# A change to a kernel

A Trainium2 kernel in raw Bass. Each change is traced through the code before it is run; then its result is given, and at the end why.

## The inputs

The reference program's inputs, by name, type and shape:

~~~text
x: float32 [1, 128, 256]
ctx_1024: float32 [1, 12544, 256]
mask_SxS2_ik0: int32 [128, 12544]
mask_BxSxS2_ff0: float32 [1, 128, 12544]
L0_xattn_W: float32 [256, 512]
L0_xattn_b: float32 [256]
L0_attn_ln_g: float32 [256]
L0_attn_ln_b: float32 [256]
L0_attn_W_qkv: float32 [256, 768]
L0_attn_b_qkv: float32 [768]
L0_attn_W_gate: float32 [256, 256]
L0_attn_b_gate: float32 [256]
L0_attn_W_proj: float32 [256, 256]
L0_attn_b_proj: float32 [256]
L0_ffn_Wg: float32 [8, 256]
L0_ffn_W1: float32 [8, 704, 256]
L0_ffn_W2: float32 [8, 704, 256]
L0_ffn_W3: float32 [8, 256, 704]
L1_xattn_w_sim: float32 [768]
L1_xattn_b_sim: float32 [1]
L1_xattn_W_qv: float32 [1024, 256]
L1_xattn_b_qv: float32 [256]
L1_attn_Wk: float32 [256, 256]
L1_attn_Wq: float32 [256, 256]
L1_attn_Wv: float32 [256, 256]
L1_attn_Wu: float32 [256, 256]
L1_attn_kln_w: float32 [16]
L1_attn_kln_b: float32 [16]
L1_attn_qln_w: float32 [16]
L1_attn_qln_b: float32 [16]
L1_ffn_ln_gamma: float32 [256]
L1_ffn_ln_beta: float32 [256]
L1_ffn_fc1_q: int32 [256, 1024]
L1_ffn_fc1_scales: float32 [2, 1024]
L1_ffn_fc1_bias: float32 [1024]
L1_ffn_fc2_q: int32 [1024, 256]
L1_ffn_fc2_scales: float32 [8, 256]
L1_ffn_fc2_bias: float32 [256]
L2_xattn_Wq: float32 [256, 256]
L2_xattn_bq: float32 [256]
L2_xattn_Wk: float32 [256, 256]
L2_xattn_bk: float32 [256]
L2_xattn_Wv: float32 [256, 256]
L2_xattn_bv: float32 [256]
L2_xattn_Wo: float32 [256, 256]
L2_xattn_bo: float32 [256]
L2_attn_Wq: float32 [256, 256]
L2_attn_Wk: float32 [256, 256]
L2_attn_Wv: float32 [256, 256]
L2_attn_Wo: float32 [256, 256]
L2_ffn_gate_w: float32 [8, 256]
L2_ffn_expert_bias: float32 [8]
L2_ffn_w_up: float32 [8, 1024, 256]
L2_ffn_w_down: float32 [8, 256, 1024]
L3_xattn_Wq: float32 [256, 256]
L3_xattn_Wk: float32 [256, 256]
L3_xattn_Wv: float32 [256, 256]
L3_xattn_Wo: float32 [256, 256]
L3_attn_q: float32 [256]
L3_attn_k: float32 [256]
L3_attn_log_decay: float32 [16]
L3_attn_norm_weight: float32 [256]
L3_attn_o_w: float32 [256, 256]
L3_ffn_gate_w: float32 [8, 256]
L3_ffn_wi_gate: float32 [8, 1024, 256]
L3_ffn_wi_up: float32 [8, 1024, 256]
L3_ffn_wo: float32 [8, 256, 1024]
~~~

## The kernel

This version passes the check below. Parts that the changes do not touch are left out, as marked.

~~~python
from contextlib import ExitStack
import numpy as np
import concourse.bass as bass
import concourse.mybir as mybir
F32 = mybir.dt.float32
F32R = mybir.dt.float32r
I32 = mybir.dt.int32
ALU = mybir.AluOpType
ACT = mybir.ActivationFunctionType
X = mybir.AxisListType.X
P = 128
D = 256
KD = D // P
H = 16
DH = D // H
# ... lines 16 to 22 stand in the diff
TC = CH // TK
TH = HC // TK
BANK = 512
E = 8
BIG = 3.0e38
MASKED = 1.0e30
# ... lines 29 to 31 left out
LAYERS = ["L0x", "L0a", "L0f", "L1x", "L1a", "L1f", "L2x", "L2a", "L2f", "L3x", "L3a", "L3f"]
FF = {"L0f": 704, "L2f": 1024, "L3f": 1024}
GATED = ("L0f", "L3f")
PACKS = {
# ... lines 36 to 38 left out
    "L1x": dict(w_qv=2048, w_sim=768, b_sim=1, b_out=256),
    "L1a": dict(qkv=1536, proj=512, ln_w=512, ln_b=512),
    "L1f": dict(ln_g=256, ln_b=256, b1=1024, b2=256),
    "L2x": dict(wq=512, wk=512, wv=512, proj=512, bq=256, bk=2, bv=256, b_out=256),
    "L2a": dict(qkv=1536, proj=512),
    "L2f": dict(gate=16, bias=8),
    "L3x": dict(wq=512, wk=512, wv=512, proj=512),
# ... lines 46 to 52 left out
def stage_lists(layers):
    lists = {e: [] for e in ("pe", "dve", "act", "pool")}
    def add(layer, **stages):
        for e, names in stages.items():
            lists[e] += [f"{layer}.{n}" for n in names]
    for layer in layers:
        add(layer, **(NORM if layer != "L3a" else {"dve": ["var", "xn"], "pool": ["rstd"]}))
        if layer == "L0x":
            add(layer, dve=["mean"], pe=["out"])
        elif layer == "L0a":
            add(layer, **NORM2)
            add(layer, pe=["gate_ps", "qkv_ps", "qkT_ps", *[f"A{b}" for b in range(4)], "num_ps"],
                dve=["g", "qk", "qblk", *[f"AT{b}" for b in range(4)]], act=["sig"])
            add(layer, **TAIL)
        elif layer == "L2a":
            add(layer, pe=["qkv_ps", "qkT_ps", *[f"A{b}" for b in range(4)], "num_ps"],
                dve=["neg", "qk", "qblk", *[f"AT{b}" for b in range(4)]], act=["elu"])
            add(layer, **TAIL)
        elif layer == "L1a":
            add(layer, pe=["qkv_ps", "qkT_ps", *[f"{n}{b}" for n in ("S", "turned") for b in range(4)], "num_ps"],
                dve=["var2", "qk", "kblk", *[f"sm{b}" for b in range(4)]],
                act=["std2", "p0", "p1", "pT0", "p2", "pT1", "p3", "pT2", "pT3"])
            add(layer, **TAIL)
        elif layer == "L3a":
            add(layer, pe=["num_ps"], dve=["V", "var2"], pool=["rstd2"])
            add(layer, **TAIL)
        elif layer == "L1x":
            add(layer, dve=["A", "AT", "max", "bat", "f", "fT"], pe=["AT_ps", "hc_ps", "fT_ps", "out"],
                pool=["gmax"], act=["bat"])
        elif layer == "L1f":
            add(layer, **NORM2)
            add(layer, pe=["z_ps", "yT_ps", "out"], dve=["w", "z", "yT"], act=["y"])
        elif layer in ("L2x", "L3x"):
            add(layer, pe=["q_ps", "qT_ps"], dve=["q", "q4"])
            if layer == "L3x":
                add(layer, dve=["abs", "onep", "ln", "decays"], act=["e", "ln1p", "decay"])
            add(layer, **TAIL)
# ... lines 90 to 93 left out
        elif layer == "L3f":
            add(layer, pe=["logit", "pos", "tokens", "back"], dve=["logit", "onehot", "slots", "tokens", "weighted"],
                act=["prob", "tokens", "back"])
        add(layer, dve=["end"])
    return lists
TB = CH // P
PAIRS = NC * NP
KEY_UNITS = CH // (HC // 2)
# ... lines 102 to 106 left out
KEPT = {"L2x": 2, "L3x": 0}
# ... lines 108 to 150 left out
def build(nc, a, layers=LAYERS):
    ctx = ExitStack()
    with ctx:
# ... lines 154 to 158 left out
        T2 = ctx.enter_context(nc.psum_tensor("T2", [P, 2, BANK], F32))
        O2 = ctx.enter_context(nc.psum_tensor("O2", [P, 2, BANK], F32))
        S4f = S4[:, :, :].rearrange("p b n -> p (b n)")
        x = sb("x", [P, D])
        xn = sb("xn", [P, D])
# ... lines 164 to 172 left out
        arena = sb("arena", [P, NK])
        ctx_in = sb("ctx_in", [P, 2, KD, HC])
        sc = sb("sc", [P, 3, CH])
        pT_at = nc.sbuf_base
        pT2 = sb("pT", [P, 2 * CH])
        pT = pT2[:, 0:4 * BANK].rearrange("p (b n) -> p b n", b=4)
# ... lines 179 to 181 left out
        wide = sb("wide", [P, NP * CH])
        fb = wide[:, 0:2 * 3 * KD * 1024].rearrange("p (b n) -> p b n", b=2)
        work_at = nc.sbuf_base
        work = sb("work", [P, 1536])
        small = sb("small", [P, 512])
# ... lines 187 to 202 left out
        mats3 = mats.rearrange("p (h n) -> p h n", h=H)
# ... lines 204 to 231 left out
        def pk(layer, name, k=None):
# ... lines 233 to 246 left out
        stats, mv, rstd, half = take(6), take(2), take(1), take(64)
        vsum, head_a, head_b, lam = take(32), take(32), take(32), take(16)
        n_half, n_best, l_new = take(16), [take(16), take(16)], [take(16), take(16)]
        alpha, l_sum, wts, wcur = take(16), take(16), take(8), take(2)
        maxes, sums, row, row_max = take(14), take(14), take(1), take(1)
        gmax, bat, rec, prob = take(1), take(1), take(1), take(8)
# ... lines 253 to 257 left out
        acc = work[:, 256:512]
        minus_half = sb("minus_half", [P, 2 * H])
        filled = sem("minus_half_filled")
        STAGES = stage_lists(layers)
        stages = {e: sem(f"{e}_stages") for e in STAGES}
        counted = {e: 0 for e in STAGES}
        def done(e, ins, name):
            assert STAGES[e][counted[e]] == name, (e, name, STAGES[e][counted[e]])
            counted[e] += 1
            ins.then_inc(stages[e], 1)
        def need(eng, e, name):
            eng.wait_ge(stages[e], STAGES[e].index(name) + 1)
# ... lines 270 to 275 left out
        def packed(eng, layer):
            eng.wait_ge(pack_in[LAYERS.index(layer) % 2], 16 * (layers.index(layer) // 2 + 1))
        L = {}
        def sems(layer, *names):
            L[layer] = {n: sem(f"{layer}_{n}") for n in names}
        for layer in layers:
            if layer == "L0x":
# ... lines 283 to 290 stand in the diff
                     "delta", "alpha", "acc_taken", "finished", "early_in", "early_ready", "early_taken",
                     "held_in")
            elif layer == "L1f":
                sems(layer, "q_in")
            elif layer == "L3f":
                sems(layer, *[f"{n}_in{b}" for n in ("up", "down") for b in range(4)], "g_ready", "act_done", "h_ready",
                     "t_ready", "t_dve", "t_act", "y_ready", "y_taken")
            elif layer in FF:
                sems(layer, "up_in0", "up_in1", "down_in0", "down_in1", "picked", "g_ready", "act_done", "h_ready", "t_ready", "t_dve", "t_act", "y_ready",
                     "y_taken")
        held = arena[:, HELD_AT:HELD_AT + len(HELD) * 2 * D].rearrange("p (u n) -> p u n", n=2 * D)
# ... lines 302 to 305 left out
        def _(sp):
            def load_pack(layer):
                n = layers.index(layer)
                if n >= 2:
                    need(sp, "dve", f"{layers[n - 2]}.end")
                w = sum(PACKS[layer].values())
                slot = LAYERS.index(layer) % 2
                sp.dma_start(packs[slot][:, 0:w], a[f"pack_{layer}"]).then_inc(pack_in[slot], 16)
# ... lines 314 to 343 left out
            def load_quantised(layer):
                for b in range(2):
                    sp.dma_start(fb[:, b, 0:2048].bitcast(I32), a[f"fc{b + 1}_q"]).then_inc(L[layer]["q_in"], 16)
                    sp.dma_start(fb[:, b, 2048:4096], a[f"fc{b + 1}_scales"]).then_inc(L[layer]["q_in"], 16)
            def load_early(of):
# ... lines 349 to 351 left out
                if of == "L3x":
                    sp.wait_ge(L["L2x"]["s_taken"], 4 * PAIRS)
                    load_early_weights(of, s["early_in"])
            for i, layer in enumerate(layers):
                prev = layers[i - 1] if i else None
                if layer == "L0x":
                    s = L[layer]
                    bufs = [ctx_in[:, :, :, :].rearrange("p h k n -> p (h k n)"),
                            sc[:, 0:2, :].rearrange("p a n -> p (a n)"), arena[:, 0:KD * CH]]
                    for c in range(NC):
                        for half, part in enumerate(("first", "second")):
# ... lines 363 to 370 left out
                    load_pack(layers[1])
                    sp.wait_ge(s["held_taken"], len(HELD))
                    sp.dma_start(held_out, held).then_inc(s["held_out"], 16)
                elif layer == "L1x":
                    s = L[layer]
                    def load_half(n, q):
                        if q < 2:
                            load_ctx(s[f"ctx_in{q}"], n, q)
                        else:
                            sp.dma_start(half_in(q), a["ctx_cols"][bass.ds(n, 1)].rearrange(
                                "a p k n -> p (a k) n")).then_inc(s[f"ctx_in{q}"], 16)
                    for q in range(4):
# ... lines 383 to 388 stand in the diff
                            load_half(4 * n + q, q)
# ... lines 390 to 404 stand in the diff
                    s = L[layer]
                    plan = PLANS[layer]
                    def load_mask(c):
                        dst = mask_in.bitcast(I32) if layer == "L2x" else mask_in
                        sp.dma_start(dst, a[f"mask_{layer}"][c]).then_inc(s["mask_in"], 16)
                    sp.wait_ge(s["early_ready"], VALUE_UNITS)
# ... lines 411 to 424 left out
                    if i + 1 < len(layers):
                        load_pack(layers[i + 1])
                    def load_keys(c, hf):
                        sp.wait_ge(s["t_dve"], plan.emptied(("K", c, hf, KEY_UNITS - 1)))
                        if c:
                            sp.wait_ge(s["s_ready"], 2 * (NP * (c - 1) + NP // 2 * (hf + 1)))
# ... lines 431 to 433 left out
                    def load_next_ctx(c, half):
                        if c + 1 >= NC:
                            return
                        sp.wait_ge(s["t_ready"], plan.at["K", c, 1, 2 * half + 1] + 1)
# ... lines 438 to 448 left out
                    if layer == "L2x":
                        sp.wait_ge(s["t_ready"], plan.at["K", NC - 1, 1, KEY_UNITS - 1] + 1)
                        load_early("L3x")
                    else:
                        need(sp, "pe", f"{layer}.q_ps")
                        sp.dma_start(packs[1][:, 0:sum(PACKS["L3f"].values())], a["pack_L3f"]).then_inc(pack_in[1], 16)
                        sp.wait_ge(s["s_ready"], 2 * (NP * (NC - 1) + NP // 2))
                        load_expert(0)
                        sp.wait_ge(s["s_ready"], 2 * PAIRS)
# ... lines 458 to 463 left out
                elif layer == "L3f":
# ... lines 465 to 472 left out
                elif layer in FF:
# ... lines 474 to 477 left out
                    with sp.Fori(1, E // 2) as n:
                        for b in range(2):
                            sp.wait_ge(s["g_ready"], 2 * per * n + per * (b - 1))
                            load_up(layer, 2 * n + b, b)
                            sp.wait_ge(s["y_ready"], 2 * n + (b - 1))
                            load_down(layer, 2 * n + b, b)
                if i + 1 < len(layers) and layers[i + 1] != "L3f" and (layers[i + 1] in FF or layers[i + 1] == "L1f"):
# ... lines 485 to 491 stand in the diff
            sp.wait_ge(stored, 16)
        @block.gpsimd
        def _(pool):
            def power(layer, stage, of, t, out):
                need(pool, "dve", f"{layer}.{of}")
# ... lines 497 to 499 left out
            for layer in layers:
# ... lines 501 to 507 left out
                elif layer == "L1x":
                    need(pool, "dve", f"{layer}.max")
                    done("pool", nc.gpsimd.partition_all_reduce(gmax, row_max, P, bass.bass_isa.ReduceOp.max),
                         f"{layer}.gmax")
        @block.tensor
        def _(pe):
            mm = nc.tensor.matmul
            def transposes(out, src, n, w=P):
                for t in range(n):
                    last = nc.tensor.transpose(out[0:w, t * P:(t + 1) * P], src[:, t * w:(t + 1) * w], ident)
                return last
# ... lines 519 to 522 left out
            def warm(bank, n):
                for _ in range(n):
                    mm(bank[:, 0:P], ident, ident, start=True, stop=True)
            def early(of, b, bank, free=0):
                s = L[of]
                if b == 0:
                    pe.wait_ge(s["early_in"], 48 if of == "L3x" else 32)
# ... lines 530 to 554 left out
            def tail(layer, wait):
# ... lines 556 to 559 left out
                else:
                    warm(S4[:, 0], wait)
                if layer == "L2a":
                    pe.wait_ge(L["L3x"]["early_taken"], 5)
# ... lines 564 to 566 left out
                if layer == "L2a":
                    pe.wait_ge(L["L3x"]["early_taken"], 6)
                done("pe", product(O2[:, 0, 0:D], oT, pk(layer, "proj", KD)), f"{layer}.out")
            def qkv(layer, src, wait):
                w = pk(layer, "qkv", KD)
                if layer == "L2a":
                    pe.wait_ge(L["L3x"]["early_taken"], 1)
# ... lines 574 to 580 left out
                warm(S4[:, 2], wait)
# ... lines 582 to 587 left out
            def cross(layer):
# ... lines 589 to 595 left out
                def key_unit(c, hf, nb):
# ... lines 597 to 603 left out
                    last.then_inc(s["t_ready"], 1)
                def value_unit(c, b):
# ... lines 606 to 613 left out
                    last.then_inc(s["t_ready"], 1)
                def scores(m, half):
# ... lines 616 to 618 left out
                    if m or half:
                        pe.wait_ge(s["s_taken"], 4 * m + 2 * half)
# ... lines 621 to 625 left out
                    last.then_inc(s["s_ready"], 1)
                def turn(m, g):
                    u = ("T", m, g)
                    if g == 0:
                        pe.wait_ge(s["p_ready"], 2 * m + 1)
                    if 4 * g < TB <= 4 * g + 3:
                        pe.wait_ge(s["p_ready"], 2 * m + 2)
                    bank_free(u)
                    for t in range(4):
                        i, b = divmod(4 * g + t, TB)
                        last = nc.tensor.transpose(ring(plan, u)[:, t * P:(t + 1) * P],
                                                   weights_of(2 * m + i)[:, b * P:(b + 1) * P], ident)
                    last.then_inc(s["t_ready"], 1)
                def multiply(m):
                    c, j = divmod(m, NP)
                    if j == 0:
                        if c == EARLY:
                            pe.wait_ge(s["early_taken"], VALUE_UNITS)
                        else:
                            if KEPT[layer]:
                                pe.wait_ge(s["held_in"], 16 * (HELD.index((c, 0)) // KEPT[layer] + 1))
                            pe.wait_ge(s["t_dve"], plan.emptied(("V", c, VALUE_UNITS - 1)))
                    if m % 2 == 0 and m:
                        pe.wait_ge(s["o_taken"], m // 2)
                    pe.wait_ge(s["t_dve"], plan.emptied(("T", m, 1)))
                    pe.wait_ge(s["t_act"], plan.emptied(("T", m, TURNS - 1)))
                    for t in range(2 * TB):
                        i, b = divmod(t, TB)
                        g = t % 4
                        at = (2 * (m % 2) + i) * P
                        last = mm(O2[32 * g:32 * g + 32, 1, at:at + P], vv[:, c % 2, b, j * 32:(j + 1) * 32],
                                  pT2[:, t * P:(t + 1) * P], start=(b < 4), stop=(b >= TB - 4))
                    last.then_inc(s["pv_done"], 1)
                def turn_quad(quad):
# ... lines 660 to 662 left out
                    transposes(ring(plan, u), o_sb, 4).then_inc(s["t_ready"], 1)
# ... lines 664 to 700 left out
            def dispatched(layer):
# ... lines 702 to 724 left out
                def turn(p):
                    pe.wait_ge(s["h_ready"], p + 1)
                    for j in range(2):
                        transposes(T2[:, j], hid[:, j * BANK:(j + 1) * BANK], 4).then_inc(s["t_ready"], 1)
                def down(p):
                    for i in range(2):
                        pe.wait_ge(s[f"down_in{(2 * p + i) % 4}"], 16 * (p // 2 + 1))
                    pe.wait_ge(s["t_dve"], p + 1)
                    pe.wait_ge(s["t_act"], p + 1)
# ... lines 734 to 757 left out
            def experts(layer):
# ... lines 759 to 762 left out
                def down(e, b, n):
                    w = fb[0:F // E, b, per * m:][:, 0:E * D].rearrange("p (t n) -> p t n", t=E)
                    pe.wait_ge(s[f"down_in{b}"], 16 * n + 16)
                    pe.wait_ge(s["t_dve"], e + 1)
                    pe.wait_ge(s["t_act"], e + 1)
# ... lines 768 to 770 left out
                def expert(e, b, n, first=False):
# ... lines 772 to 780 left out
                    for j in range(2):
                        last = transposes(T2[:, j], hid[:, j * F // 2:(j + 1) * F // 2], 4, F // E)
                        last.then_inc(s["t_ready"], 1)
# ... lines 784 to 790 left out
            for layer in layers:
                norm(layer)
                packed(pe, layer)
                if layer == "L0x":
# ... lines 795 to 801 left out
                    for u, (c, b) in enumerate(HELD):
                        first = bufs[c % 3].rearrange("p (h k n) -> p h k n", h=2, k=KD)[:, 0]
# ... lines 804 to 826 left out
                if layer in ("L0a", "L2a"):
# ... lines 828 to 834 left out
                    if layer == "L2a":
                        pe.wait_ge(L["L3x"]["early_taken"], 4)
# ... lines 837 to 843 left out
                elif layer == "L1a":
                    pe.wait_ge(L["L2x"]["early_taken"], 4)
# ... lines 846 to 871 left out
                elif layer == "L1f":
# ... lines 873 to 883 left out
                    pe.wait_ge(L["L2x"]["early_taken"], VALUE_UNITS)
# ... lines 885 to 894 left out
                elif layer in FF:
                    need(pe, "dve", f"{layer}.xT")
                    if layer == "L2f":
                        pe.wait_ge(L["L3x"]["early_taken"], VALUE_UNITS)
                    done("pe", product(O2[:, 0, 0:E], xT, pk(layer, "gate", KD)), f"{layer}.logit")
                    (dispatched if layer == "L3f" else experts)(layer)
                elif layer == "L1x":
                    s = L[layer]
                    warm(O2[:, 1], 9)
                    need(pe, "dve", f"{layer}.A")
                    done("pe", transposes(T2[:, 1], x2, KD), f"{layer}.AT_ps")
                    need(pe, "dve", f"{layer}.AT")
                    def sim(n, q, first=False):
                        pe.wait_ge(s[f"ctx_in{q}"], 16 * n + 16)
                        if q >= 2 or not first:
                            pe.wait_ge(s["s_taken"], 4 * n + (q - 1))
                        for n0, n1 in ((0, BANK), (BANK, HC)):
                            for k in range(KD):
                                last = mm(S4f[:, q % 2 * 2 * BANK + n0:q % 2 * 2 * BANK + n1], x2T[:, k, :],
                                          half_in(q)[:, k, n0:n1], start=(k == 0), stop=(k == KD - 1))
                        last.then_inc(s["s_ready"], 1)
                    for q in range(4):
                        sim(0, q, True)
                    with pe.Fori(1, NC // 2) as n:
                        for q in range(4):
# ... lines 920 to 960 stand in the diff
                    done("pe", transposes(S4[:, 1], arena[:, 512:768], 2), f"{layer}.fT_ps")
                    warm(T2[:, 0], 3)
                    need(pe, "dve", f"{layer}.fT")
                    w = pk(layer, "w_qv", 8)
                    fT = arena[:, 1024:1024 + 768].rearrange("p (k n) -> p k n", k=6)
                    for k in range(8):
                        last = mm(O2[:, 1, 0:D], xT[:, k, :] if k < 2 else fT[:, k - 2, :], w[:, k, :],
# ... lines 968 to 970 left out
        def _(act):
            def cross(layer):
                s = L[layer]
                plan = PLANS[layer]
                bias = pk(layer, "bk") if layer == "L2x" else None
                def key_unit(c, hf, nb):
                    u = ("K", c, hf, nb)
                    act.wait_ge(s["t_ready"], plan.at[u] + 1)
# ... lines 979 to 982 left out
                    dst = keys_hl[:, 0, nb * (HC // 2):(nb + 1) * (HC // 2)]
                    src = ring(plan, u)[:, 0:HC // 2]
# ... lines 985 to 989 left out
                def take_turned(m, g):
                    u = ("T", m, g)
                    act.wait_ge(s["t_ready"], plan.at[u] + 1)
                    if m:
                        act.wait_ge(s["pv_done"], m)
                    nc.scalar.activation(pT2[:, g * BANK:(g + 1) * BANK], ring(plan, u), ACT.Copy).then_inc(s["t_act"], 1)
                def take_quad(quad):
                    act.wait_ge(s["pv_done"], 2 * (quad + 1))
                    if quad:
                        act.wait_ge(s["t_ready"], plan.at["O", quad - 1] + 1)
                    nc.scalar.activation(o_sb[:, :], O2[:, 1, :], ACT.Copy).then_inc(s["o_taken"], 1)
                def soften(n):
                    c, h = divmod(n, H)
                    act.wait_ge(s["s_taken"], 4 * (n // 2) + 3 + n % 2)
                    nc.scalar.activation(weights_of(n), weights_of(n), ACT.Exp, bias=n_best[c % 2][:, h:h + 1],
                                         scale=-1.0, accum_out=l_new[c % 2][:, h:h + 1]).then_inc(s["p_ready"], 1)
# ... lines 1006 to 1030 left out
                for m in range(PAIRS):
# ... lines 1032 to 1043 left out
                    if m % NP == NP - 2:
                        act.wait_ge(s["delta"], m // NP + 1)
                        nc.scalar.activation(alpha, alpha, ACT.Exp).then_inc(s["alpha"], 1)
# ... lines 1047 to 1049 left out
            def dispatched(layer):
# ... lines 1051 to 1053 left out
                for p in range(E // 2):
# ... lines 1055 to 1060 left out
                    act.wait_ge(s["t_ready"], 2 * p + 2)
                    nc.scalar.activation(hidT[:, 4:8, :].rearrange("p t n -> p (t n)"), T2[:, 1], ACT.Copy) \
                        .then_inc(s["t_act"], 1)
            def experts(layer):
# ... lines 1065 to 1068 left out
                def expert(e):
# ... lines 1070 to 1072 left out
                    act.wait_ge(s["t_ready"], 2 * e + 2)
                    nc.scalar.activation(hidT[0:F // E, 4:8, :].rearrange("p t n -> p (t n)"), T2[0:F // E, 1, :],
                                         ACT.Copy).then_inc(s["t_act"], 1)
# ... lines 1076 to 1078 left out
            def take_early(of, b, bank):
                s = L[of]
                act.wait_ge(s["early_ready"], b + 1)
                nc.scalar.activation(vv[:, EARLY % 2, 2 * b:2 * b + 2, :].rearrange("p t n -> p (t n)"), bank,
                                     ACT.Copy).then_inc(s["early_taken"], 1)
            for layer in layers:
                if layer == "L0x":
# ... lines 1086 to 1088 left out
                    for c in range(NC):
                        act.wait_ge(s[f"second_in{c % 3}"], 16 * (c // 3 + 1))
                        half = bufs[c % 3].rearrange("p (h k n) -> p h k n", h=2, k=KD)[:, 1]
                        for k in range(KD):
                            nc.scalar.activation(half[:, k], half[:, k], ACT.Copy,
                                                 accum_out=parts4[:, c, 1, k:k + 1]).then_inc(s["second_summed"], 1)
# ... lines 1095 to 1106 left out
                elif layer == "L1a":
# ... lines 1108 to 1112 left out
                    def soft(b):
                        need(act, "dve", f"{layer}.sm{b}")
                        piece = mats[:, b * BANK:(b + 1) * BANK]
                        done("act", nc.scalar.activation(piece, piece, ACT.Exp), f"{layer}.p{b}")
                    def take_turned(b):
                        need(act, "pe", f"{layer}.turned{b}")
                        done("act", nc.scalar.activation(matsT[:, b * BANK:(b + 1) * BANK], S4[:, b], ACT.Copy),
                             f"{layer}.pT{b}")
# ... lines 1121 to 1125 left out
                elif layer == "L1f":
                    for b, bank in ((4, T2[:, 0]), (5, T2[:, 1]), (6, O2[:, 1])):
                        take_early("L2x", b, bank)
                    need(act, "dve", f"{layer}.z")
                    done("act", nc.scalar.activation(hid, hid, ACT.Silu), f"{layer}.y")
                elif layer in ("L2x", "L3x"):
                    cross(layer)
                elif layer in FF:
                    if layer == "L2f":
                        take_early("L3x", 6, T2[:, 1])
                    if layer != "L0f":
                        need(act, "dve", f"{layer}.logit")
                        done("act", nc.scalar.activation(prob, prob, ACT.Exp, accum_out=row), f"{layer}.prob")
                    (dispatched if layer == "L3f" else experts)(layer)
                elif layer == "L1x":
# ... lines 1141 to 1162 stand in the diff
            def link(ins):
                owned["dve"] += 1
                ins.then_inc(own["dve"], 1)
                dve.wait_ge(own["dve"], owned["dve"])
            def bcast(ap, n, inner=True):
                m = ap.shape[1]
                if inner:
                    return ap.unsqueeze(2).to_broadcast([P, m, n])
                return ap.unsqueeze(1).to_broadcast([P, n, m])
# ... lines 1172 to 1177 left out
            def norm(layer):
                variance(x[:, :], layer, "var")
                need(dve, "pool", f"{layer}.rstd")
                done("dve", scaled(xn[:, :], x[:, :]), f"{layer}.xn")
                if layer == "L3a":
                    need(dve, "dve", f"{layer}.xn")
# ... lines 1184 to 1215 left out
                link(V.tensor_tensor(eye_a, eye_a, C["before"], ALU.mult))
# ... lines 1217 to 1230 left out
            def dispatched(layer):
# ... lines 1232 to 1252 left out
                for p in range(E // 2):
# ... lines 1254 to 1259 left out
                    dve.wait_ge(s["t_ready"], 2 * p + 1)
                    V.tensor_copy(hidT[:, 0:4, :].rearrange("p t n -> p (t n)"), T2[:, 0]).then_inc(s["t_dve"], 1)
                take_slots(E // 2 - 1)
                dve.wait_ge(s["y_ready"], E // 2 + 1)
            def experts(layer):
# ... lines 1265 to 1271 left out
                def expert(e, b, first=False):
                    V.tensor_copy(wcur[:, b:b + 1], wts[:, bass.ds(e, 1)]).then_inc(s["picked"], 1)
# ... lines 1274 to 1286 left out
                    dve.wait_ge(s["t_ready"], 2 * e + 1)
                    V.tensor_copy(hidT[0:F // E, 0:4, :].rearrange("p t n -> p (t n)"), T2[0:F // E, 0, :]) \
                        .then_inc(s["t_dve"], 1)
# ... lines 1290 to 1295 left out
            def cross(layer):
# ... lines 1297 to 1299 left out
                def key_unit(c, hf, nb):
# ... lines 1301 to 1309 left out
                    ins.then_inc(s["t_dve"], 1)
                def value_unit(c, b):
                    u = ("V", c, b)
                    dve.wait_ge(s["t_ready"], plan.at[u] + 1)
                    if c >= 2:
                        dve.wait_ge(s["pv_done"], NP * (c - 1))
                    V.tensor_copy(vv[:, c % 2, 2 * b:2 * b + 2, :].rearrange("p t n -> p (t n)"), ring(plan, u)) \
                        .then_inc(s["t_dve"], 1)
                def take_turned(m, g):
                    u = ("T", m, g)
                    dve.wait_ge(s["t_ready"], plan.at[u] + 1)
                    if m:
                        dve.wait_ge(s["pv_done"], m)
                    V.tensor_copy(pT2[:, g * BANK:(g + 1) * BANK], ring(plan, u)).then_inc(s["t_dve"], 1)
                def take_quad(quad):
                    u = ("O", quad)
                    dve.wait_ge(s["t_ready"], plan.at[u] + 1)
# ... lines 1327 to 1331 left out
                    last.then_inc(s["t_dve"], 1)
# ... lines 1333 to 1340 left out
                def take_scores(n, i):
                    c, h = divmod(n, H)
                    m = n // 2
                    dve.wait_ge(s["s_ready"], 2 * m + i + 1)
                    if i:
                        dve.wait_ge(s["s_taken"], 4 * m + n % 2 + 1)
                    elif m >= 2:
                        dve.wait_ge(s["t_ready"], plan.at["T", m - 2, TURNS - 1] + 1)
                    before, after = (n_half, n_best[c % 2]) if i else (n_best[1 - c % 2], n_half)
                    V.tensor_tensor_reduce(
                        weights_of(n)[:, i * HC:(i + 1) * HC], S4f[:, n % 2 * 2 * BANK:n % 2 * 2 * BANK + HC],
                        mask_bias[:, i * HC:(i + 1) * HC], 1.0, before[:, h:h + 1],
                        ALU.add, ALU.min, after[:, h:h + 1]).then_inc(s["s_taken"], 1)
                def sum_up(c):
                    dve.wait_ge(s["p_ready"], H * (c + 1))
# ... lines 1356 to 1359 left out
                def add_up(c):
# ... lines 1361 to 1363 left out
                    dve.wait_ge(s["t_dve"], plan.emptied(("O", 4 * c + 3)))
                    V.tensor_tensor(acc, acc, oc, ALU.add).then_inc(s["finished"], 1)
# ... lines 1366 to 1417 left out
                for m in range(PAIRS):
# ... lines 1419 to 1431 left out
                    if j == NP - 2:
                        dve.wait_ge(s["s_taken"], 4 * (m + 2))
# ... lines 1434 to 1454 left out
            for layer in layers:
# ... lines 1456 to 1458 left out
                if layer == "L0x":
# ... lines 1460 to 1473 left out
                    dve.wait_ge(s["first_summed"], NC)
                    dve.wait_ge(s["second_summed"], KD * NC)
# ... lines 1476 to 1601 left out
                elif layer in FF:
# ... lines 1603 to 1634 left out
                    if layer == "L2f":
                        variance(yacc, layer, "var3")
                        link(V.tensor_tensor(x[:, :], x[:, :], xn[:, :], ALU.add))
# ... lines 1638 to 1640 left out
                elif layer == "L1x":
                    s = L[layer]
                    w = pk(layer, "w_sim")
                    link(V.tensor_tensor(x2[:, :], xn[:, :], w[:, 0:D], ALU.mult))
                    link(V.tensor_reduce(row, x2[:, :], X, ALU.add))
                    link(V.tensor_tensor(row, row, pk(layer, "b_sim"), ALU.add))
                    link(V.tensor_tensor(x2[:, :], xn[:, :], w[:, 2 * D:3 * D], ALU.mult))
                    done("dve", V.tensor_tensor(x2[:, :], x2[:, :], w[:, D:2 * D], ALU.add), f"{layer}.A")
                    need(dve, "pe", f"{layer}.AT_ps")
                    done("dve", V.tensor_copy(x2T[:, :, :].rearrange("p k n -> p (k n)"), T2[:, 1, 0:D]), f"{layer}.AT")
                    dve.wait_ge(L["L0x"]["held_out"], 16)
                    with dve.Fori(0, NC) as c:
                        for i in range(2):
                            dve.wait_ge(s["s_ready"], 2 * c + (i + 1))
                            V.tensor_scalar(arena[:, bass.ds(c * CH + i * HC, HC)],
# ... lines 1656 to 1698 stand in the diff
                    residual(layer, O2[:, 1, 0:D])
def blocks(w):
    k = w.shape[0] // P
    return w.reshape(k, P, w.shape[1]).transpose(1, 0, 2).reshape(P, k * w.shape[1])
def rows(*vs):
    return [np.broadcast_to(np.reshape(v, (1, -1)), (P, np.size(v))) for v in vs]
# ... lines 1705 to 1715 left out
def layout(i):
    c = i["ctx_1024"][0]
    L0W = i["L0_xattn_W"]
    turned = np.arange(D).reshape(KD, NP // 2, 2, DH).transpose(0, 2, 3, 1).ravel()
# ... lines 1720 to 1756 left out
    for layer, names in ups.items():
# ... lines 1758 to 1773 left out
~~~

## The check

Each version is built for the chip and then run in the instruction-level simulator with its race detector on. The run must end, and the outputs must be finite and agree with the reference within bounds. A version can fail by a data race, a semaphore race, a deadlock, NaN or inf, wrong values, a read of memory that it has not written, or a refusal by the build. The simulator fills memory that was never written with NaN and refuses most reads of bytes that still belong to an earlier tile.

## Change 1, to the kernel above

~~~diff
--- before.py
+++ after.py
@@ -16,7 +16,7 @@
 HH = H // KD
 NP = H // 2
 NK = 12544
-TK = 112
+TK = 128
 HC = 896
 CH = 2 * HC
 NC = NK // CH
@@ -283,8 +283,8 @@
                 sems(layer, "first_in0", "first_in1", "first_in2", "second_in0", "second_in1", "second_in2",
                      "first_summed", "second_summed", "wv_in", "held_ready", "held_taken", "held_out")
             elif layer == "L1x":
-                sems(layer, "ctx_in0", "ctx_in1", "ctx_in2", "ctx_in3", "s_ready", "s_taken", "p_ready", "nat_in0", "nat_in1", "t_ready", "t_dve", "t_act",
-                     "pv_ready", "pv_taken")
+                sems(layer, "ctx_in0", "ctx_in1", "ctx_in2", "ctx_in3", "s_ready", "s_taken", "p_ready", "nat_in0", "nat_in1", "nat_in2", "nat_in3", "t_ready", "t_dve", "t_act",
+                     "pv_ready")
             elif layer in ("L2x", "L3x"):
                 sems(layer, "ctx_in0", "ctx_in1", "mask_in", "mask_taken", "up_taken", "keys_in0", "keys_in1",
                      "s_ready", "s_taken", "p_ready", "t_ready", "t_dve", "t_act", "pv_done", "o_taken",
@@ -383,6 +383,8 @@
                         if q == 2 and prev:
                             need(sp, "dve", f"{prev}.end")
                         load_half(q, q)
+                    if i + 1 < len(layers):
+                        load_pack(layers[i + 1])
                     with sp.Fori(1, NC // 2) as n:
                         for q in range(4):
                             sp.wait_ge(s["s_ready"], 4 * n + (q - 3))
@@ -390,15 +392,13 @@
                     for q in range(2):
                         sp.wait_ge(s["s_ready"], 2 * NC - 5 + q)
                         load_half(2 * NC - 2 + q, q)
-                    def load_nat(n, half):
-                        sp.dma_start(fb[0:TK, half, 0:TH * D], a["ctx_rows"][bass.ds(n, 1)].rearrange(
-                            "a p n -> p (a n)")).then_inc(s[f"nat_in{half}"], 16)
-                    for half in range(2):
-                        load_nat(half, half)
-                    with sp.Fori(1, NC) as c:
-                        for half in range(2):
-                            sp.wait_ge(s["pv_ready"], 2 * c - 1 + half)
-                            load_nat(2 * c + half, half)
+                    def load_nat(n):
+                        sp.dma_start(wide[:, (n % 4) * HC * KD:(n % 4 + 1) * HC * KD], a["ctx_rows"][n]) \
+                            .then_inc(s[f"nat_in{n % 4}"], 16)
+                    for n in range(2 * NC):
+                        if n >= 4:
+                            sp.wait_ge(s["pv_ready"], n - 3)
+                        load_nat(n)
                     sp.wait_ge(s["s_ready"], 2 * NC)
                     load_early("L2x")
                 elif layer in ("L2x", "L3x"):
@@ -485,7 +485,7 @@
                     if prev:
                         need(sp, "dve", f"{prev}.end")
                     (load_first if layers[i + 1] in FF else load_quantised)(layers[i + 1])
-                if i + 2 < len(layers) and layers[i + 1] not in ("L2x", "L3x") and layers[i + 2] != "L3f":
+                if i + 2 < len(layers) and layers[i + 1] not in ("L1x", "L2x", "L3x") and layers[i + 2] != "L3f":
                     load_pack(layers[i + 2])
             need(sp, "dve", f"{layers[-1]}.end")
             sp.dma_start(a["out"], x[:, :]).then_inc(stored, 16)
@@ -920,41 +920,35 @@
                             sim(n, q)
                     for q in range(2):
                         sim(NC // 2, q)
-                    def turn(c, half, first=False):
-                        pe.wait_ge(s["p_ready"], 2 * c + half + 1)
-                        if half or not first:
-                            pe.wait_ge(s["t_dve"], 2 * c + half)
-                            pe.wait_ge(s["t_act"], 2 * c + half)
-                        for g in range(2):
-                            last = transposes(T2[:, g], sc[:, half, 4 * g * TK:(4 * g + 4) * TK], 4, TK)
-                            last.then_inc(s["t_ready"], 1)
-                    def multiply(c, half, first=False):
-                        pe.wait_ge(s[f"nat_in{half}"], 16 * c + 16)
-                        if not first:
-                            pe.wait_ge(s["pv_taken"], 2 * c - 1 + half)
-                        for g in range(2):
-                            pe.wait_ge(s["t_act" if g else "t_dve"], 2 * c + half + 1)
-                            for i in range(4):
-                                t = 4 * g + i
-                                last = mm(O2[:, half, 0:D], pT[0:TK, 2 * half + g, i * P:(i + 1) * P],
-                                          fb[0:TK, half, t * D:(t + 1) * D], start=(t == 0), stop=(t == TH - 1))
+                    def turn(n):
+                        pe.wait_ge(s["p_ready"], n + 1)
+                        if n:
+                            pe.wait_ge(s["t_dve"], n)
+                            pe.wait_ge(s["t_act"], n)
+                        for g, blocks in ((0, 4), (1, TH - 4)):
+                            transposes(T2[:, g], sc[:, n % 2, 4 * g * TK:(4 * g + blocks) * TK], blocks) \
+                                .then_inc(s["t_ready"], 1)
+                    def multiply(n):
+                        pe.wait_ge(s[f"nat_in{n % 4}"], 16 * (n // 4 + 1))
+                        for t in range(TH):
+                            if t in (0, 4):
+                                pe.wait_ge(s["t_act" if t else "t_dve"], n + 1)
+                            last = mm(O2[:, 0, 0:D], pT[:, 2 * (n % 2) + t // 4, t % 4 * P:(t % 4 + 1) * P],
+                                      wide[:, (n % 4) * HC * KD + t * D:(n % 4) * HC * KD + (t + 1) * D],
+                                      start=(n == 0 and t == 0), stop=(n == 2 * NC - 1 and t == TH - 1))
                         last.then_inc(s["pv_ready"], 1)
-                    turn(0, 0, True)
-                    turn(0, 1)
-                    multiply(0, 0, True)
-                    turn(1, 0)
-                    multiply(0, 1, True)
-                    turn(1, 1)
-                    multiply(1, 0)
-                    with pe.Fori(2, NC) as c:
-                        turn(c, 0)
-                        multiply(c - 1, 1)
-                        turn(c, 1)
-                        multiply(c, 0)
-                    multiply(NC - 1, 1)
-                    need(pe, "dve", f"{layer}.bat")
-                    done("pe", mm(O2[:, 0, 0:D + 1], mats3[:, 0, :], work[:, 512:512 + D + 1], start=True, stop=True),
-                         f"{layer}.hc_ps")
+                    warm(T2[:, 1], 20)
+                    turn(0)
+                    for n in range(1, 2 * NC):
+                        turn(n)
+                        multiply(n - 1)
+                        if n == 2:
+                            need(pe, "dve", f"{layer}.bat")
+                            done("pe", mm(O2[:, 1, 0:D + 1], sc[:, 2, 0:P], work[:, 512:512 + D + 1], start=True, stop=True),
+                                 f"{layer}.hc_ps")
+                    multiply(2 * NC - 1)
+                    warm(T2[:, 0], 3)
+                    need(pe, "dve", f"{layer}.f")
                     warm(T2[:, 0], 6)
                     need(pe, "dve", f"{layer}.f")
                     transposes(S4[:, 0], arena[:, 0:512], 4)
@@ -1141,22 +1135,17 @@
                     s = L[layer]
                     need(act, "pool", f"{layer}.gmax")
                     need(act, "dve", f"{layer}.max")
-                    def soften(c, first):
-                        for half in range(2):
-                            if not first:
-                                act.wait_ge(s["t_ready"], 4 * c + (2 * half - 2))
-                            nc.scalar.activation(sc[:, half, 0:HC], arena[:, bass.ds(c * CH + half * HC, HC)], ACT.Exp,
-                                                 bias=rec, accum_out=sums[:, bass.ds(2 * c + half, 1)]) \
-                                .then_inc(s["p_ready"], 1)
-                            act.wait_ge(s["t_ready"], 4 * c + (2 * half + 2))
-                            if not first:
-                                act.wait_ge(s["pv_ready"], 2 * c + half - 1)
-                            nc.scalar.activation(pT[0:TK, 2 * half + 1, :], T2[0:TK, 1, :], ACT.Copy) \
-                                .then_inc(s["t_act"], 1)
-                    soften(0, True)
-                    with act.Fori(1, NC) as c:
-                        soften(c, False)
                     done("act", nc.scalar.activation(bat, row_max, ACT.Exp, bias=gmax, scale=1.0), f"{layer}.bat")
+                    for n in range(2 * NC):
+                        if n >= 2:
+                            act.wait_ge(s["t_ready"], 2 * (n - 1))
+                        nc.scalar.activation(sc[:, n % 2, 0:HC], arena[:, n * HC:(n + 1) * HC], ACT.Exp, bias=rec,
+                                             accum_out=sums[:, n:n + 1]).then_inc(s["p_ready"], 1)
+                        act.wait_ge(s["t_ready"], 2 * n + 2)
+                        if n >= 2:
+                            act.wait_ge(s["pv_ready"], n - 1)
+                        nc.scalar.activation(pT[:, 2 * (n % 2) + 1, 0:(TH - 4) * P], T2[:, 1, 0:(TH - 4) * P], ACT.Copy) \
+                            .then_inc(s["t_act"], 1)
         @block.vector
         def _(dve):
             V = nc.vector
@@ -1656,43 +1645,33 @@
                                             S4f[:, i * 2 * BANK:i * 2 * BANK + HC], row, None, ALU.add, ALU.max,
                                             accum_out=maxes[:, bass.ds(2 * c + i, 1)]).then_inc(s["s_taken"], 1)
                     dve.wait_ge(s["s_taken"], 2 * NC)
-                    link(V.memset(acc, 0.0))
                     link(V.tensor_reduce(row_max, maxes, X, ALU.max))
                     done("dve", V.tensor_scalar(rec, row_max, -1.0, None, ALU.mult), f"{layer}.max")
                     need(dve, "pool", f"{layer}.gmax")
                     link(V.tensor_scalar(gmax, gmax, -1.0, None, ALU.mult))
-                    def turned(c, i, first):
-                        dve.wait_ge(s["t_ready"], 4 * c + (2 * i + 1))
-                        if not first:
-                            dve.wait_ge(s["pv_ready"], 2 * c + i - 1)
-                        V.tensor_copy(pT[0:TK, 2 * i, :], T2[0:TK, 0, :]).then_inc(s["t_dve"], 1)
-                    def multiplied(c, i):
-                        dve.wait_ge(s["pv_ready"], 2 * c + i + 1)
-                        V.tensor_tensor(acc, O2[:, i, 0:D], acc, ALU.add).then_inc(s["pv_taken"], 1)
-                        dve.wait_ge(s["pv_taken"], 2 * c + i + 1)
-                    turned(0, 0, True)
-                    turned(0, 1, True)
-                    multiplied(0, 0)
-                    with dve.Fori(1, NC) as c:
-                        turned(c, 0, False)
-                        multiplied(c - 1, 1)
-                        turned(c, 1, False)
-                        multiplied(c, 0)
-                    multiplied(NC - 1, 1)
-                    dve.wait_ge(s["p_ready"], 2 * NC)
-                    need(dve, "act", f"{layer}.bat")
+                    f = [arena[:, k * D:(k + 1) * D] for k in range(3)]
+                    def turned(n):
+                        dve.wait_ge(s["t_ready"], 2 * n + 1)
+                        if n >= 2:
+                            dve.wait_ge(s["pv_ready"], n - 1)
+                        V.tensor_copy(pT[:, 2 * (n % 2), :], T2[:, 0]).then_inc(s["t_dve"], 1)
                     V.tensor_copy(work[:, 512:512 + D], xn[:, :])
                     V.memset(work[:, 512 + D:512 + D + 1], 1.0)
-                    done("dve", V.tensor_copy(mats3[:, 0, :], bat.to_broadcast([P, P])), f"{layer}.bat")
-                    f = [arena[:, k * D:(k + 1) * D] for k in range(3)]
+                    need(dve, "act", f"{layer}.bat")
+                    done("dve", V.tensor_copy(sc[:, 2, 0:P], bat.to_broadcast([P, P])), f"{layer}.bat")
+                    for n in range(2 * NC):
+                        turned(n)
+                        if n == 3:
+                            need(dve, "pe", f"{layer}.hc_ps")
+                            link(V.reciprocal(wts[:, 0:1], O2[:, 1, D:D + 1]))
+                            link(V.tensor_scalar(f[2], O2[:, 1, 0:D], wts[:, 0:1], None, ALU.mult))
+                            link(V.tensor_tensor(f[2], f[2], xn[:, :], ALU.mult))
+                    dve.wait_ge(s["p_ready"], 2 * NC)
                     link(V.tensor_reduce(rec, sums, X, ALU.add))
                     link(V.reciprocal(rec, rec))
-                    link(V.tensor_scalar(f[0], acc, rec, None, ALU.mult))
-                    link(V.tensor_tensor(f[1], xn[:, :], f[0], ALU.mult))
-                    need(dve, "pe", f"{layer}.hc_ps")
-                    link(V.reciprocal(rec, O2[:, 0, D:D + 1]))
-                    link(V.tensor_scalar(f[2], O2[:, 0, 0:D], rec, None, ALU.mult))
-                    done("dve", V.tensor_tensor(f[2], f[2], xn[:, :], ALU.mult), f"{layer}.f")
+                    dve.wait_ge(s["pv_ready"], 2 * NC)
+                    link(V.tensor_scalar(f[0], O2[:, 0, 0:D], rec, None, ALU.mult))
+                    done("dve", V.tensor_tensor(f[1], xn[:, :], f[0], ALU.mult), f"{layer}.f")
                     need(dve, "pe", f"{layer}.fT_ps")
                     done("dve", V.tensor_copy(arena[:, 1024:1024 + 768], S4f[:, 0:768]), f"{layer}.fT")
                     need(dve, "pe", f"{layer}.out")
~~~

### Trace

1. Hunks in order.
 - Constants: `TK` 112 to 128, so `TH = HC // TK` is 7 and `TC` is 14.
 - L1x semaphores: adds `nat_in2`, `nat_in3`; drops `pv_taken`.
 - SP: `load_pack(layers[i + 1])` now sits inside L1x; `load_nat` uses four slots of `wide`, 1792 columns each, unrolled for n = 0..13; the trailing pack condition now excludes L1x.
 - PE: `turn`/`multiply` unrolled; accumulation stays in `O2[:, 0]`; `hc_ps` moves to `O2[:, 1]` with stationary operand `sc[:, 2, 0:P]`.
 - ACT: `bat` moves ahead of the exp loop; the loop is unrolled.
 - DVE: `acc` and `multiplied` go; `bat` copy, `f[2]` and the reciprocal move earlier; `wts[:, 0:1]` is a new temporary.

2. Shapes. A chunk is 7 blocks of 128 rows, 7 × 256 = 1792 = `HC * KD` columns. Four slots end at column 7168 of `wide`, whose width is `NP * CH` = 14336. `turn` emits 4 blocks to `T2[:, 0]` (512 columns) and 3 to `T2[:, 1]` (384). ACT copies `0:(TH - 4) * P` = 384 and DVE copies 512, so neither reads an unwritten column. The `multiply` index `t // 4, t % 4` stays within those. The layout of `ctx_rows` is left out.

3. Pack move. `load_pack("L1a")` has n = 4 and waits `L0f.end`, which depends on nothing SP issues later. The excluded case is exactly the call made at the end of L0f's trip (`layers[i + 1] == "L1x"`), so the pack is loaded once. That closes.

4. Slots of `wide`. `load_nat(n)` for n >= 4 waits `pv_ready >= n - 3`. `multiply(n - 4)` is the (n − 3)th increment, so load 4 waits for 1, load 8 for 5, load 13 for 10. PE waits `16 * (n // 4 + 1)` on `nat_in{n % 4}`: 16 for n = 0, 32 for n = 4, 64 for n = 13 on `nat_in1`. Each semaphore has one DMA in flight, since the next load in that slot follows its consumer. The Trainium skill's DMA page asks for just this, one semaphore per in-flight slot. Whether `half_in(2)` or `half_in(3)` lies in the newly used columns cannot be told; its definition is left out.

5. Buffer `sc`. ACT writes `sc[:, n % 2]` after `t_ready >= 2 * (n - 1)`. Turn n − 2 brings t_ready to 2n − 2, so n = 2 waits for 2 and n = 13 for 24. PE reads after `p_ready >= n + 1`. Closed both ways.

6. Buffers `pT` and `T2`. DVE and ACT overwrite `pT[:, 2 * (n % 2) ...]` after `pv_ready >= n - 1`, the increment of `multiply(n - 2)`. `turn(n)` waits `t_dve >= n` and `t_act >= n` before reusing T2. The new `warm(T2[:, 1], 20)` comes after PE has waited on `L1x.AT`, the DVE copy out of that bank, so there is no collision there. The later `warm(T2[:, 0], 3)` follows `multiply(13)`, which waited `t_dve >= 14`.

7. Accumulation. `start` is true only at n = 0, t = 0 and stop at n = 13, t = 6, in bank `O2[:, 0]`. The interleaved `hc_ps` group has start in bank `O2[:, 1]`. The Trainium skill's PSUM page says a starting matmul clears written-bits over one bank only, so the open group is not disturbed. The first matmul covers all 256 columns. DVE reads `O2[:, 0]` after `pv_ready >= 2 * NC`, the last multiply. Closed.

8. Deadlock. PE at n = 2 waits `dve.bat`; DVE does that before `turned(0)`, after `act.bat`, which ACT does first after `gmax` and `max`. DVE at n = 3 waits `hc_ps`, which PE issues right after `multiply(1)` in trip 2; `turned(3)` needs t_ready 7 from trip 3, already past it. Stage order A, AT, max, bat, f, fT is kept on DVE, and AT_ps, hc_ps, fT_ps on PE. No cycle.

9. Early `f[2]`. It writes `arena[:, 512:768]`, read by exp 0 (columns 0..895). DVE has waited t_ready 7, hence PE had p_ready 4, hence exp 0 is complete. `f[0]` and `f[1]` follow `p_ready >= 14`. Closed.

10. The moved `bat` activation. Its line is `nc.scalar.activation(bat, row_max, ACT.Exp, bias=gmax, scale=1.0)`. It reads `row_max` and `gmax`. Writers of `gmax`: Pool's `partition_all_reduce(gmax, ...)`, covered by `need(act, "pool", f"{layer}.gmax")`, and then DVE's `link(V.tensor_scalar(gmax, gmax, -1.0, None, ALU.mult))`. Is the second ordered before ACT's read?

11. DVE's sequence is `done(... "max")`, `need(dve, "pool", gmax)`, then the negation. ACT's two waits are `pool.gmax` and `dve.max`. `dve.max` is incremented before the negation, and `pool.gmax` is the same event that releases the negation. `link` increments only `own["dve"]`, on which only `dve` waits there. So both engines are released by the same Pool increment, one to rewrite `gmax` in place and the other to read it.

12. Could a reverse edge order them? DVE waits `act.bat` only before the copy to `sc[:, 2]`, after the negation has been issued. Neither direction has an edge. The Trainium skill's overview says engines run in parallel unless a semaphore stands between them, so this is unordered.

13. Before the change, `bat` came after every exp. Those waited on t_ready, PE's later turns waited on `t_dve`, and DVE's `turned` came after the linked negation. That chain ordered the read; moving the line ahead of the loop took it away. If ACT also read the un-negated value, the exponent would be `row_max + max` instead of `row_max - max`, a value consequence of the same race.

14. Weighing. The `gmax` read against DVE's write is unordered on every schedule, occurs before the exp loop, and needs no left-out line. The possible overlap of `half_in` with `wide` is unproved and would also be a data race. Nothing printed points to a build refusal or hang. The forecast is a data race on `gmax` between ACT and DVE.

Verdict before the run: it fails with a data race (chance of passing: 4 in 100).

### Result

The version failed with a data race.

~~~text
RaceCondition: Single-core race (core 0)
READ(small) without proper synchronization with prior op WRITE(small) which is DVE instruction #141, but this READ is only synchronized with DVE instructions through #140.
Prior Instruction I-15275 : DVE TensorScalarPtr wait:S[pool_stages]>=6 out=[dt.float32@small_set+337:[[512, 128], [1, 1]]] in=[dt.float32@small_set+337:[[512, 128], [1, 1]], -1] op0=AluOpType.mult reverse0=False op1=AluOpType.bypass reverse1=False apply_transpose=False is_tensor_scalar_addr=False is_scalar_tensor_tensor=False is_tensor_tensor_scan=False negate_second_output=False  update:S[dve_own]++1
Current Instruction I-12206 : ACT Activation wait:S[dve_stages]>=32 out=[dt.float32@small_set+338:[[512, 128], [1, 1]]] in=[dt.float32@small_set+336:[[512, 128], [1, 1]], dt.float32@small_set+337:[[512, 128], [1, 1]], 1, 0] func=ActivationFunctionType.Exp  update:S[act_stages]++1
~~~

## Trying a fix

Steps 10 to 12 found it: DVE instruction #141 is the negation of `gmax` (small+337). ACT's `bat` activation waits `dve_stages` >= 32, `L1x.max`, and is synchronized only through #140. A stage counted by the negation itself supplies the missing edge and keeps `bat` early.

~~~diff
--- before.py
+++ after.py
@@ -78,5 +78,5 @@
             add(layer, **TAIL)
         elif layer == "L1x":
-            add(layer, dve=["A", "AT", "max", "bat", "f", "fT"], pe=["AT_ps", "hc_ps", "fT_ps", "out"],
+            add(layer, dve=["A", "AT", "max", "neg", "bat", "f", "fT"], pe=["AT_ps", "hc_ps", "fT_ps", "out"],
                 pool=["gmax"], act=["bat"])
         elif layer == "L1f":
@@ -1135,5 +1135,5 @@
                     s = L[layer]
                     need(act, "pool", f"{layer}.gmax")
-                    need(act, "dve", f"{layer}.max")
+                    need(act, "dve", f"{layer}.neg")
                     done("act", nc.scalar.activation(bat, row_max, ACT.Exp, bias=gmax, scale=1.0), f"{layer}.bat")
                     for n in range(2 * NC):
@@ -1649,5 +1649,5 @@
                     done("dve", V.tensor_scalar(rec, row_max, -1.0, None, ALU.mult), f"{layer}.max")
                     need(dve, "pool", f"{layer}.gmax")
-                    link(V.tensor_scalar(gmax, gmax, -1.0, None, ALU.mult))
+                    done("dve", V.tensor_scalar(gmax, gmax, -1.0, None, ALU.mult), f"{layer}.neg")
                     f = [arena[:, k * D:(k + 1) * D] for k in range(3)]
                     def turned(n):
~~~

The new count is reached only after `max` and the negation, so both `rec` and the negated `gmax` are ready for ACT. DVE's wait for `bat` comes later, so no cycle forms. `need` computes its counts from the list, and no semaphore is added. What remains is a fault the first stop hid, chiefly a `half_in` or early-load region overlapping the `nat` slots, whose definitions are left out. Chance of passing: 83 in 100.

The patched version passed the check.

The run confirms that counting the negation closes the race; it was not run on a chip. The patch cures the fault and keeps `bat` ahead of the exps. Exp 0 reads `rec`, not `gmax`, yet still stands behind `bat`, as it stood behind the Pool stage before; `bat` could also be issued after exp 0. The kept `pool` wait is now redundant, since DVE awaited that stage. The feared overlap of `nat` slots, a guess at left-out lines, did not show.

## Why change 1 failed

A stage count orders only the work that precedes its increment. The wait on `max` and the wait on Pool's `gmax` both name events before the in-place rewrite, and `link` raises a semaphore that ACT does not await. Before the change, the `t_dve` chain of step 13 protected the read. On a chip, ACT could take the un-negated maximum as bias (not run).

The trace in hindsight. The forecast was right, and by the real cause. Steps 10 to 13 decided it, and they hold. The recounts hold too: 7 blocks, 1792 columns, `pv_ready` 10 for load 13, `t_ready` 24 for exp 13.

Step 4's doubt about `half_in` rested on left-out lines. The patched version leaves `load_nat` and the slots of `wide` alone, and its pass settles that doubt for the checker only.

To carry over. When an instruction is moved earlier, past waits that ordered it indirectly, find the last writer of each operand, in-place rewrites included. Check that a wait, directly or through a chain, still orders the read after that write, and not only after the stage that released the writer.
